# A change to a kernel

A Trainium2 kernel in raw Bass. Each change is traced through the code before it is run; then its result is given, and at the end why.

## The inputs

From the reference program:

~~~python
kernel_name = 'mk_hybrid_d2_jaxref_r8_0e72be'
~~~

The reference program's inputs, by name, type and shape:

~~~text
L0_attn_a_query: float32 [2, 1024, 256]
L0_attn_a_w_q: float32 [256, 2048]
L0_attn_a_b_q: float32 [2048]
L0_attn_a_w_k: float32 [256, 2048]
L0_attn_a_b_k: float32 [2048]
L0_attn_a_w_v: float32 [256, 2048]
L0_attn_a_b_v: float32 [2048]
L0_attn_a_w_o: float32 [2048, 256]
L0_attn_a_b_o: float32 [256]
L0_attn_b_Wk: float32 [256, 256]
L0_attn_b_Wv: float32 [256, 256]
L0_attn_b_Wo: float32 [256, 256]
L0_attn_b_ln_gamma: float32 [256]
L0_attn_b_ln_beta: float32 [256]
L0_ffn_w_gate_up: float32 [2048, 256]
L0_ffn_w_proj: float32 [256, 1024]
L1_attn_a_Wq: float32 [256, 256]
L1_attn_a_Wk: float32 [64, 256]
L1_attn_a_Wv: float32 [64, 256]
L1_attn_a_Wo: float32 [256, 256]
L1_attn_b_Wq: float32 [2048, 256]
L1_attn_b_Wk: float32 [2048, 256]
L1_attn_b_Wv: float32 [2048, 256]
L1_attn_b_Wo: float32 [256, 2048]
L1_ffn_SU_ug: float32 [256]
L1_ffn_SU_dp: float32 [1024]
L1_ffn_Wscale_ug: float32 [2048]
L1_ffn_Wscale_dp: float32 [256]
L1_ffn_W_up: float32 [1024, 256]
L1_ffn_W_gate: float32 [1024, 256]
L1_ffn_W_down: float32 [256, 1024]
~~~

## The kernel

This version passes the check below. Parts that the changes do not touch are left out, as marked.

~~~python
from contextlib import ExitStack
import concourse.bass as bass
from concourse import mybir
F32 = mybir.dt.float32
F32R = mybir.dt.float32r
BF16 = mybir.dt.bfloat16
ALU = mybir.AluOpType
ACT = mybir.ActivationFunctionType
AX = mybir.AxisListType
P = 128
BATCH, SEQ, D = 2, 1024, 256
TOK = BATCH * SEQ
# ... lines 13 to 85 left out
                    nc.vector.tensor_tensor(dst[1][:, c, cols], turned[g % 2][c][:, :],
                                            dst[0][:, c, cols].bitcast(F32), ALU.subtract).then_inc(low_done, 1)
        @block.scalar
        def _(act):
            act.wait_ge(mv_done, NT)
            nc.scalar.activation(std[:, :], mv[:, :, 1], ACT.Sqrt, bias=consts["eps"][:, 0:1]).then_inc(std_done, 1)
            for g in range(NG):
                act.wait_ge(turn_done, g + 1)
                for c in range(DC):
                    out = (dst[0] if split else dst)[:, c, g * GT * P:(g + 1) * GT * P]
                    if gamma_beta is None:
                        op = nc.scalar.activation(out, turned[g % 2][c][:, :], ACT.Copy)
                    else:
                        op = nc.scalar.activation(out, turned[g % 2][c][:, :], ACT.Identity,
                                                  scale=gamma_beta[:, c:c + 1],
                                                  bias=gamma_beta[:, DC + c:DC + c + 1])
                    op.then_inc(copy_done, 1)
        @block.tensor
        def _(pe):
            for g in range(NG):
                if g >= 2:
                    pe.wait_ge(low_done if split else copy_done, (g - 1) * DC)
                pe.wait_ge(xn_done, g * GT + GT)
                for c in range(DC):
                    for j in range(GT):
                        mm = nc.tensor.transpose(turned[g % 2][c][:, j * P:(j + 1) * P],
                                                 xn[g % 2][:, j, c * P:(c + 1) * P], consts["ident"][:, :])
                mm.then_inc(turn_done, 1)
def causal_attention(nc, name, X, consts, pack, cap_dram, slopes=None, out_bias=None):
    alibi = slopes is not None
    CLIP = 1024.0
    H, L = 0, 1
    NPAIR = BATCH * HEADS // 2
    NHALF = BATCH * HEADS
    NU = NHALF * QT
    PER_B = NHALF // BATCH
    FAR = 3.0e38
    with Scope(nc, name) as s:
        raw = s.sb("raw", [P, RAW])
        wqk = [[s.sb(f"wqk{e}{p}", [P, 4 * DH], F32R) for p in "hl"] for e in range(2)]
        wv = [s.sb(f"wv{p}", [P, DC, 2 * DH], F32R) for p in "hl"]
        wo = [[s.sb(f"wo{i}{p}", [P, 2, D], F32R) for p in "hl"] for i in range(2)]
        bqk = [s.sb(f"bqk{i}", [P, 4]) for i in range(2)]
        XT = [s.sb(f"XT{p}", [P, DC, SEQ], F32R) for p in "hl"]
        q = [[s.sb(f"q{i}{p}", [P, SEQ], F32R) for p in "hl"] for i in range(2)]
        k = [[s.sb(f"k{i}{p}", [P, SEQ], F32R) for p in "hl"] for i in range(2)]
        V = [[s.sb(f"V{i}{p}", [P, QT, 2 * DH], F32R) for p in "hl"] for i in range(2)]
        prob = [s.sb(f"prob{i}", [P, (i + 5) * P]) for i in range(4)]
        pT = [[s.sb(f"pT{i}{p}", [P, 6 + 2 * i, 2 * P], F32R) for p in "hl"] for i in range(2)]
        aT = [[s.sb(f"aT{i}{p}", [P, 2 * P], F32R) for p in "hl"] for i in range(2)]
        part = [s.sb(f"part{i}", [P, 2, D]) for i in range(2)]
        cap = s.sb("cap", [P, SEQ])
        nmin = s.sb("nmin", [P, 2 * QT])
        rsum = s.sb("rsum", [P, 2 * QT])
        rinv = s.sb("rinv", [P, 2 * QT])
        stats = s.sb("stats", [P, QT, 6])
        mv = s.sb("mv", [P, QT, 2])
        vare = s.sb("vare", [P, QT])
        rstd = s.sb("rstd", [P, QT])
        xn = s.sb("xn", [P, QT, D])
        if alibi:
            slope = [s.sb(f"slope{i}", [P, SEQ]) for i in range(2)]
        if out_bias is not None:
            bsum = s.sb("bsum", [P, D])
            bvT = [s.sb(f"bvT{p}", [P, 2, P], F32R) for p in "hl"]
        S = [s.ps(f"S{i}", [P, SEQ]) for i in range(2)]
        A = [s.ps(f"A{i}", [P, 4 * P]) for i in range(4)]
        raw_in, cap_in = s.sem("raw_in"), s.sem("cap_in")
        slope_in = [s.sem(f"slope_in{i}") for i in range(2)]
        prep_done, wh_done, wl_done = s.sem("prep_done"), s.sem("wh_done"), s.sem("wl_done")
        full, high_done, low_done, o_out = s.sem("full"), s.sem("high_done"), s.sem("low_done"), s.sem("o_out")
        score_done, s_read, capped = s.sem("score_done"), s.sem("s_read"), s.sem("capped")
        nmin_done, exp_done, rinv_done = s.sem("nmin_done"), s.sem("exp_done"), s.sem("rinv_done")
        added, bias_done = s.sem("added"), s.sem("bias_done")
        stat_done, mv_done, vare_done, rstd_done, xn_done = (s.sem(x) for x in ("stat", "mv", "vare", "rstd", "xn"))
        block = s.block()
        def others(U):
            if U == -1:
                return [("x", 0, i) for i in range(4)] + [
                    ("q", 0, 0), ("k", 0, 0), ("v", 0, 0), ("v", 0, 1), ("q", 0, 1), ("k", 0, 1),
                    ("v", 0, 2), ("v", 0, 3)]
            n, u = divmod(U, QT)
            m = n // 2
            out = []
            if n % PER_B == PER_B - 1 and n + 1 < NHALF:
                b = (n + 1) // PER_B
                out += {0: [("x", b, 0), ("x", b, 1)], 1: [("x", b, 2), ("x", b, 3)], 2: [("q", n + 1, 0)],
                        3: [("k", n + 1, 0), ("v", m + 1, 0)], 4: [("q", n + 1, 1)],
                        5: [("k", n + 1, 1), ("v", m + 1, 1)], 6: [("v", m + 1, 2)], 7: [("v", m + 1, 3)]}[u]
            elif n + 1 < NHALF:
# ... lines 176 to 182 stand in the diff
            at = n if u >= 4 else n - 1
            if 0 <= at < NHALF:
                out.append((kind, at, g))
            return out
        def turns(U):
            n, u = divmod(U - 2, QT)
            return [("t", U - 2, a) for a in range(u // 4 + 1)] if 0 <= U - 2 < NU else []
        LAST = NU + 4
        order = []
        for U in range(-1, LAST):
            order += turns(U) + others(U)
        pos = {x: i for i, x in enumerate(order)}
        high_no, low_no, out_no = {}, {}, {}
        for x in order:
            if x[0] not in ("c", "o"):
                high_no[x] = len(high_no) + 1
            if x[0] == "o":
                out_no[x] = len(out_no) + 1
            else:
                low_no[x] = len(low_no) + 1
        wsteps = [(m, x) for m in range(NPAIR)
                  for x in ["qk0", "v", "qk1", "o"] + (["bv"] if out_bias is not None and m < NPAIR // 2 else [])]
        w_no = {x: i + 1 for i, x in enumerate(wsteps)}
        def batch(n):
            return n // PER_B
        def bank(x):
            return A[pos[x] % 4]
        def ready(eng, x):
            if x[0] == "o":
                eng.wait_ge(o_out, out_no[x])
            else:
                eng.wait_ge(low_done, low_no[x])
        def at(U):
            return U % (2 * QT)
        QK = {e: slice(e * 4 * DH, (e + 1) * 4 * DH) for e in range(2)}
        WV = slice(8 * DH, 12 * DH)
        WO = slice(12 * DH, 12 * DH + 2 * D)
        BQK, BV = 12 * DH + 2 * D, 12 * DH + 2 * D + 4
        SC = -DH ** -0.5
        @block.sync
        def _(sp):
            def load(m):
                if m > 0:
                    sp.wait_ge(wl_done, w_no[m - 1, "o"])
                    if (m - 1, "bv") in w_no:
                        sp.wait_ge(wl_done, w_no[m - 1, "bv"])
                sp.dma_start(raw[:, :], pack[m % (HEADS // 2)]).then_inc(raw_in, 16)
            def load_slope(n):
                if n >= 2:
                    sp.wait_ge(nmin_done, (n - 1) * QT)
                h = n % HEADS
                sp.dma_start(slope[n % 2][:, :], slopes[h:h + 1, :].broadcast_to([P, SEQ])
                             ).then_inc(slope_in[n % 2], 16)
            load(0)
            sp.dma_start(cap[:, :], cap_dram).then_inc(cap_in, 16)
            if out_bias is not None:
                sp.dma_start(bsum[:, :], out_bias).then_inc(cap_in, 16)
            if alibi:
                load_slope(0)
                load_slope(1)
            for m in range(1, NPAIR):
                load(m)
                if alibi:
                    load_slope(2 * m)
                    load_slope(2 * m + 1)
        @block.gpsimd
        def _(pool):
            pool.wait_ge(cap_in, 32 if out_bias is not None else 16)
            def prescale(m):
                pool.wait_ge(raw_in, 16 * (m + 1))
                for e in range(2):
                    cols = raw[:, e * 4 * DH:e * 4 * DH + 2 * DH]
                    nc.gpsimd.tensor_scalar(cols, cols, SC, None, ALU.mult).then_inc(prep_done, 1)
                nc.gpsimd.tensor_scalar(bqk[m % 2][:, 0:2], raw[:, BQK:BQK + 2], SC, None,
                                        ALU.mult).then_inc(prep_done, 1)
                nc.gpsimd.tensor_copy(bqk[m % 2][:, 2:4], raw[:, BQK + 2:BQK + 4]).then_inc(prep_done, 1)
            def low(m, what):
                pool.wait_ge(wh_done, w_no[m, what])
                if what == "bv":
                    src = raw[:, BV:BV + 2].unsqueeze(2).broadcast_to([P, 2, P])
                    dst, hi = bvT[L][:, :, :], bvT[H][:, :, :]
                elif what == "v":
                    src, dst, hi = raw[:, WV], wv[L].rearrange("p c n -> p (c n)"), wv[H].rearrange("p c n -> p (c n)")
                elif what == "o":
                    src = raw[:, WO]
                    dst, hi = (wo[m % 2][x].rearrange("p e n -> p (e n)") for x in (L, H))
                else:
# ... lines 270 to 1719 left out
~~~

## The check

Each version is built for the chip and then run in the instruction-level simulator with its race detector on. The run must end, and the outputs must be finite and agree with the reference within bounds. A version can fail by a data race, a semaphore race, a deadlock, NaN or inf, wrong values, a read of memory that it has not written, or a refusal by the build. The simulator fills memory that was never written with NaN and refuses most reads of bytes that still belong to an earlier tile. The race detector takes semaphore waits and drains, with what follows from them, as order. Queue order serves between TensorE's matmuls and transposes, except in the row-tile case below; on another engine it does not order a compute instruction's write after an earlier compute instruction's read, whatever the distance. It also counts as data races, when nothing orders them, two engines on one PSUM bank and 32-partition quadrant, reads included; two matmuls from different row tiles of one tiling mode into one bank and quadrant; and two Pool instructions in which different Q7 cores both read or both write the same 16 partitions, the cores being counted from each operand's start partition. A wait on an engine's compute instruction covers its earlier compute instructions. Most reads of SBUF or PSUM bytes last written under another tensor's name are refused, padding included.

## Change 1, to the kernel above

~~~diff
--- before.py
+++ after.py
@@ -176,7 +176,8 @@
                 out += {1: [("q", n + 1, 0)], 3: [("k", n + 1, 0)], 4: [("q", n + 1, 1)],
                         5: [("k", n + 1, 1)]}.get(u, [])
                 if m + 1 < NPAIR and n % PER_B < PER_B - 2:
-                    out += {3: [("v", m + 1, 2 * (n % 2))], 7: [("v", m + 1, 2 * (n % 2) + 1)]}.get(u, [])
+                    early = 1 if n % 2 else 2
+                    out += {early: [("v", m + 1, 2 * (n % 2))], 3: [("v", m + 1, 2 * (n % 2) + 1)]}.get(u, [])
             if out_bias is not None and n < PER_B and n % 2 == 0 and u == 0:
                 out.append(("c", m, 0))
             kind, g = ("pv", "o")[u % 2], (u - 4) // 2 % 4
~~~

### Trace

1. The diff has one hunk, inside `others(U)`, for halves that do not end a batch. `v(m+1,·)` moves from u=3 and u=7. For even n, piece 0 goes to u=2 and piece 1 to u=3. For odd n, piece 2 goes to u=1 and piece 3 to u=3. Touched: `order`, `pos`, `high_no`, `low_no`, the A banks through `pos[x] % 4`, the `V` buffers, `wv`, and the semaphores `full`, `high_done`, `low_done`. No new tensor or semaphore.

2. Are all four pieces still produced once? For pair m with n=2m, the list gives pieces 0 and 1, and n=2m+1 gives 2 and 3. The old list gave the same set. The dictionary keys 1 and 3 (odd) or 2 and 3 (even) stay distinct, so none is dropped. The batch-end branch with u=3,5,6,7 is untouched, and `U == -1` still makes the first pair. Coverage closes.

3. Do banks or counts break? `pos`, `high_no` and `low_no` are all rebuilt from the new `order`, and `ready` uses `low_no[x]` or `out_no[x]`. A v piece occupies one A tensor of 4*P = 512 fp32, one bank. The bank number moves with its user. Renumbering through these tables is consistent.

4. Where do the PV steps stand? `kind, g = ("pv", "o")[u % 2], (u - 4) // 2 % 4`, with `at = n if u >= 4 else n - 1`. At u=0 this gives g=-2%4=2, so pv(n-1,2). At u=1 it is o(n-1,2). At u=2, g=-1%4=3, so pv(n-1,3). At u=3 it is o(n-1,3), and at u=4 pv(n,0). The last PV of half n-1 therefore runs two units into half n.

5. Which V buffer does each touch? `V` has two buffers, i in range(2), for pairs, matching the other m % 2 buffers. Take n=4, m=2, where the branch is taken for PER_B of 4 or 8. v(3,0) writes V[1]. pv(3,3) belongs to half 3, pair 1, and reads V[1]. It holds the last two query tiles of a causal half, so it needs all keys, tiles 0 and 1 included. Piece 0 of four covers exactly tiles 0 and 1 (512 bank columns, 2*DH columns per tile).

6. What is the order at n=4, u=2? `out += {early: ...}` runs before the final `out.append((kind, at, g))`, so the new list is [v(3,0), pv(3,3)]. Before the change, pv(3,3) stood at u=2 and v(3,0) at u=3, so V[1] was last read before it was refilled. The new order puts the refill ahead of the last read.

7. Can a printed wait still protect the read? A wait on the completion of v(3,0)'s matmuls used to cover pv(3,3), since a wait on an engine's compute instruction covers its earlier compute instructions. Now pv(3,3) comes later on TensorE, so that cover is gone. The V copies come from another engine, and the Trainium skill's overview page says engines run in parallel and are ordered only by semaphores. The bank rotation does not help: the pv uses the next bank and needs only an entry four places back released. The turned probabilities for query tiles 6 and 7 come from `turns` at u=0 and u=1, earlier than v(3,0) in `order`, so their wait does not reach the V copy either.

8. Could an explicit wait for the old PV stand before the V copy? The copy and matmul bodies are left out. Such a wait would not necessarily hang, because pv(3,3) needs only earlier evacuations. Its presence cannot be settled from these lines.

9. Odd n: for n=3, v(2,2) is at u=1 and writes V[0]. The pending PVs pv(2,2) and pv(2,3) belong to pair 1 and read V[1]. Pair 0 ended with pv(1,3) at n=2, u=2. That move is harmless for V.

10. Weights: `wv` is single and `wsteps` runs qk0, v, qk1, o, then bv where `out_bias` is given and `m < NPAIR // 2`. v(m+1,0) needs wv(m+1) one unit earlier than before. Where the conversions are placed is left out, so a cycle there cannot be shown. XT is shared inside a batch and does not change for these halves.

11. Forecast: the certain fact is the reversal at even n, u=2, where V tiles 0 and 1 of the pair-parity buffer are refilled with no printed order against pv(n-1,3). With the likely implicit cover, this is met first as an unordered write against a TensorE read. Stale weight placement (deadlock) ranks below it, and an unseen explicit wait would make it pass.

Verdict before the run: it fails with a data race (chance of passing: 30 in 100).

### Result

The version failed with a data race.

~~~text
RaceCondition: Single-core race (core 0)
WRITE(at1_V0h) without proper synchronization with prior op READ(at1_V0h) which is PE instruction #508, but this WRITE is only synchronized with PE instructions through #506.
Prior Instruction I-1422 :  PE Matmult out=[dt.float32@at1_A3_set:[[512, 128], [1, 256]]] in=[dt.float32r@at1_pT1l_set:[[2048, 128], [1, 256]], dt.float32r@at1_V0h_set+128:[[2048, 128], [1, 128]]] start_tensor_calc=False stop_tensor_calc=False tile_size=(128, 128) tile_position=(0, 0) 
Current Instruction I-9662 : ACT Activation wait:S[at1_full]>=67 out=[dt.float32r@at1_V0h_set:[[2048, 128], [1, 512]]] in=[dt.float32@at1_A2_set:[[512, 128], [1, 512]], 0, 1, 0] func=ActivationFunctionType.Copy  update:S[at1_high_done]++1
~~~

## Trying a fix

Step 6 found this reversal. The message shows it at n=2, u=2: the ACT copy of v(2,0) from A2 writes V0h after full>=67, which reaches PE #506, while pv(1,3), PE #508 into A3, still reads V0h at offset 128, key tile 1.

~~~diff
--- before.py
+++ after.py
@@ -184,5 +184,5 @@
             at = n if u >= 4 else n - 1
             if 0 <= at < NHALF:
-                out.append((kind, at, g))
+                out.insert(0 if n % 2 == 0 and u == 2 else len(out), (kind, at, g))
             return out
         def turns(U):
~~~

At even n, u=2 the list becomes pv(n-1,3), then v(m+1,0), so the wait for the v matmuls also covers the old V reads. The tables are rebuilt, with no count or space added, and v(m+1,0) stays at u=2. Left-out code might fix weight conversions or releases by unit, and a race there could still be hidden. The failing copy had already passed its full wait, which makes a weight deadlock less likely. Chance of passing: 84 in 100.

The patched version passed the check.

The run confirms the order of `pv(n-1,3)` before `v(m+1,0)`; the patched version was not run on a chip. "key tile 1" is false: `V` rows are 2048 = 8 × 256 columns, so offset 128 is the second head's half of key tile 0. The patch cures the fault and keeps every unit of the change, giving up only the refill's place before the PV. By the same order, piece 0 at u=3, in one list with piece 1 because a second key 3 would drop one of them, should also remove the reversal; that was not run.

## Why change 1 failed

The rule comes from the check: a wait on an engine's compute instruction covers its earlier compute instructions, not later ones. Before the change the PV stood a unit ahead of the refill, so the copy's wait for the refill's matmuls also covered the old read of V. A chip would be exposed too: the Trainium skill's overview says engines are ordered only by semaphores, so ACT may replace pair 0's V before PE reads it. That was not run.

The trace in hindsight. The forecast was right. Steps 6 and 7 decided it. The traced instance was n=4 with V[1]; the reported one is the same reversal at n=2 with V[0], a case that needs `PER_B` above 4.

Step 11 is too wide: "the certain fact is the reversal at even n, u=2". At n=0, `at` is -1, so no PV is appended and nothing is reversed. Where `n % PER_B` is `PER_B - 2`, the branch adds no v piece. The try's "At even n, u=2 the list becomes pv(n-1,3), then v(m+1,0)" is too wide in the same two cases.

Step 8 left open an explicit wait in the left-out copy body; the message shows no sufficient order on the write. Step 7's cover by `full` was an inference from left-out bodies, which the message and the passing run bear out. Step 10's weight-placement doubt is settled for the check by the patched version, which keeps the units of the change.

To carry over. When a producer is moved earlier in a generated work list whose completion wait also protects buffer reuse, find the last reader of the old contents and check its position relative to the producer, inside the same unit as well. Include readers carried over from the previous pair.
